# A change to a kernel

A Trainium2 kernel in raw Bass. Each change is traced through the code before it is run; then its result is given, and at the end why.

## The inputs

The reference program's inputs, by name, type and shape:

~~~text
x: float32 [32, 128, 256]
ctx_1024: float32 [32, 128, 256]
mask_BxS2_ik0: int32 [32, 128]
g_xattn: float32 [2]
g_ffn: float32 [2]
L0_xattn_W_Q: float32 [256, 256]
L0_xattn_b_Q: float32 [256]
L0_xattn_W_K: float32 [256, 256]
L0_xattn_b_K: float32 [256]
L0_xattn_W_V: float32 [256, 256]
L0_xattn_b_V: float32 [256]
L0_xattn_W_O: float32 [256, 256]
L0_xattn_b_O: float32 [256]
L0_ffn_router_w: float32 [256, 8]
L0_ffn_router_b: float32 [8]
L0_ffn_W1: float32 [8, 256, 1024]
L0_ffn_b1: float32 [8, 1024]
L0_ffn_W2: float32 [8, 1024, 256]
L0_ffn_b2: float32 [8, 256]
L1_xattn_Wq: float32 [256, 256]
L1_xattn_Wk: float32 [256, 256]
L1_xattn_Wv: float32 [256, 256]
L1_ffn_router_w: float32 [8, 256]
L1_ffn_w_gate: float32 [8, 512, 256]
L1_ffn_w_up: float32 [8, 512, 256]
L1_ffn_w_down: float32 [8, 256, 512]
~~~

## The kernel

This version passes the check below. Parts that the changes do not touch are left out, as marked.

~~~python
from contextlib import ExitStack
import numpy as np
import concourse.bass as bass
from concourse import mybir
F32 = mybir.dt.float32
F32R = mybir.dt.float32r
I32 = mybir.dt.int32
U32 = mybir.dt.uint32
ACT = mybir.ActivationFunctionType
ALU = mybir.AluOpType
AX = mybir.AxisListType
B, S, D, NH, DK = 32, 128, 256, 16, 16
T = B * S
E = 8
F0, F1 = 1024, 512
G = 4
NG = B // G
TS = 256
REG = T + TS
NT = (2 * T - E) // TS + E
ROW = D + 2
ROWS = (D + 1, D + 2)
W0N = 2 * F0 + 8 * D + 8
W1N = 2 * 2 * F1 + 4 * D
EPS = 1e-5
JIT = 0.02
# ... lines 27 to 34 stand in the diff
C_IOTA = 512
C_REG = C_IOTA + 32
C_LT = C_REG + 32
# ... lines 38 to 41 left out
def constants():
# ... lines 43 to 55 left out
    c[:, C_PAD + D] = 4 * T
    return c
class Mark:
    def __init__(self, sem, keys, step=1):
        self.sem, self.step, self.n = sem, step, 0
        self.keys = [k if isinstance(k, tuple) else (k,) for k in keys]
# ... lines 62 to 64 left out
    def __call__(self, *key):
        assert self.keys[self.n] == key, (self.sem.name, key, self.keys[self.n])
# ... lines 67 to 71 left out
    def up(self):
        self.n += 1
        return self.sem, 1
# ... lines 75 to 80 left out
    def wait_ge(self, sem, n):
        if n > self.been.get(sem.name, 0):
            self.eng.wait_ge(sem, n)
            self.been[sem.name] = n
class Part:
    def __init__(self, g, lo, hi):
        self.g, self.lo, self.hi, self.n, self.key = g, lo, hi, hi - lo, (g, lo)
        self.js, self.bs = slice(lo, hi), slice(g * G + lo, g * G + hi)
        self.e0 = 16 * g + 4 * hi + 9
        late = g >= NG - 2
        self.lt = (self.e0 + 4, self.e0 + 5)
# ... lines 92 to 104 stand in the diff
def program(nc, A):
    ctx = ExitStack()
    with ctx:
        def sb(name, shape, dt=F32):
            return ctx.enter_context(nc.sbuf_tensor(name, shape, dt))
        def mark(name, keys, step=1):
            return Mark(ctx.enter_context(nc.semaphore(name)), keys, step)
# ... lines 112 to 114 left out
        ys_d = [nc.dram_tensor("ys_scr", (2 * T, D), F32, kind="Internal").ap(), A["out"].rearrange("b s d -> (b s) d")]
        cst = sb("cst", [128, NC_])
        X = sb("X", [128, B, D])
        KXR = sb("KXR", [128, 2 * 4096], F32R)
        PTR = sb("PTR", [128, 4096], F32R)
        VA = sb("VA", [128, 3, 2, VC])
        OS = sb("OS", [128, 512])
        WR = sb("WR", [128, 4, 2, 2, D], F32R)
        QR = sb("QR", [128, 2, 2, 2, 512], F32R)
# ... lines 124 to 143 left out
        rs = sb("rs", [128, 2, 4, G])
        rsi = sb("rsi", [128, 2, 2, G], I32)
# ... lines 146 to 169 left out
        KX = KXR[:, :].rearrange("p (r z m h k) -> p r z m h k", r=2, z=2, m=2, h=8)
        KXF = KXR[:, :].bitcast(F32).rearrange("p (r n) -> p r n", r=2)
        XS = [QR[:, r, :, 0, :] for r in range(2)]
        WH = KXR[:, 0:4096]
        WL = KXR[:, 4096:8192]
        HS = [v.rearrange("p (z f n) -> p z f n", z=2, f=8) for v in (PTR[:, 0:4096], WR[:, :, :, :, :].rearrange("p w z t n -> p (w z t n)"))]
        XT = PTR[:, 0:2048].rearrange("p (z t n) -> p z t n", z=2, t=2)
        CT = PTR[:, 2048:4096].rearrange("p (z t n) -> p z t n", z=2, t=2)
# ... lines 178 to 180 left out
        KT = U1[:, 0:4096].bitcast(F32R).rearrange("p (r b z m k) -> p r b z m k", r=2, b=G, z=2, m=2)
# ... lines 182 to 184 left out
        CX = U2[:, 2048:4096].rearrange("p (r t n) -> p r t n", r=2, t=2)
# ... lines 186 to 193 left out
        yo = U4[:, 4 * ROW:4 * ROW + 4 * D].rearrange("p (r a d) -> p r a d", r=2, a=2)
        PS = [ctx.enter_context(nc.psum_tensor(f"ps{i}", [128, 512], F32)) for i in range(8)]
        SB_, PTB, OB, BK, BO_, HBK, YB, XB = PS[0:3], PS[3:5], PS[5], PS[6], PS[7], PS[0:4], PS[4:6], PS[6:8]
# ... lines 197 to 199 left out
        def xr(g):
            return XR if g < NG - 1 else XR2
        LL = range(2)
        units = [(L, i) for L in LL for i in range(NU)]
        bats = [(L, b) for L in LL for b in range(B)]
        gt2 = [(L, g, t) for L in LL for g in range(NG) for t in range(2)]
        grps = [(L, g) for L in LL for g in range(NG)]
        prts = [(L,) + p.key for L in LL for p in PARTS]
        prt2 = [k + (t,) for k in prts for t in range(2)]
        tiles = [(L, i) for L in LL for i in range(NT)]
        NFs = (8, 4)
        hid = [(L, i, q) for L in LL for i in range(NT) for q in range(4)]
        tile2 = [(L, i, a) for L in LL for i in range(NT) for a in range(2)]
        d_ws = [mark(f"d_ws{n}", [0], 16) for n in range(4)]
        d_bq, d_cst, d_small = mark("d_bq", [0], 16), mark("d_cst", [0], 16), mark("d_small", range(5), 16)
# ... lines 215 to 221 stand in the diff
        d_fw = [mark(f"d_fw{n}", tiles, 16) for n in range(4)]
        d_b1 = [mark(f"d_b1{r}", [i for i in range(NT) if i % 2 == r], 16) for r in range(2)]
# ... lines 224 to 229 left out
        s_kz = mark("s_kz", [(L, r) for L in LL for r in range(2)])
# ... lines 231 to 235 left out
        m_s, m_t, m_av = (mark(n, units) for n in ("m_s", "m_t", "m_av"))
        m_xt, m_q, m_k, m_v = (mark(n, gt2) for n in ("m_xt", "m_q", "m_k", "m_v"))
        m_o, a_o = mark("m_o", bats), mark("a_o", bats)
        m_ot, m_op = mark("m_ot", range(B)), mark("m_op", range(B))
        m_lt, m_lg, m_rk = mark("m_lt", prt2), mark("m_lg", prts), mark("m_rk", prts)
# ... lines 241 to 247 stand in the diff
        p_mf, v_mk = mark("p_mf", range(NG)), mark("v_mk", range(NG))
        v_on, v_xup = mark("v_on", bats), mark("v_xup", bats)
# ... lines 250 to 257 left out
        m_h, a_h, a_hh, v_h = mark("m_h", hid), mark("a_h", hid), mark("a_hh", hid), mark("v_h", hid)
        v_hm = mark("v_hm", [k[1:] for k in hid if k[0] == 1])
        m_dn, v_y = mark("m_dn", tile2), mark("v_y", [k for k in tile2 if k[0] == 0])
        a_y = mark("a_y", [k for k in tile2 if k[0] == 1])
        m_y = (v_y, a_y)
        a_w = [mark(f"a_w{n}", tiles) for n in range(4)]
        v_w1, v_w2, p_w0, p_w3 = (mark(n, tiles) for n in ("v_w1", "v_w2", "p_w0", "p_w3"))
        l_w = (p_w0, v_w1, v_w2, p_w3)
        v_c, p_c = chain("v_c"), chain("p_c")
        def w_cols(L, wb, n):
            nf, o2 = NFs[L], (2 * F0, 4 * F1)[L]
# ... lines 269 to 299 left out
        before, place = {}, {}
        for L in LL:
# ... lines 302 to 306 left out
            for n in range(2):
                place[L, "k", 0, n] = place[L, "q", 0, n] = (BK, BO_)[n]
                place[L, "v", 0, n] = SB_[n]
                place[L, "xt", 0, n] = (SB_[2], PTB[0])[n]
        pt_place, pt_before, turns = {}, {}, []
        for s in range(FIRST, LAST):
            if 0 <= s < NU:
                turns.append((("p", s), a_pt, s))
            if (b := bat(s, 6)) is not None:
                turns.append((("o", b), v_on, b))
        for n, (use, _, _) in enumerate(turns):
            pt_place[use] = PTB[n % 2]
# ... lines 319 to 323 left out
                w.wait_ge(*empty[L, n])
        def bank_free(w, *use):
# ... lines 326 to 332 stand in the diff
            w.wait_ge(*v_on[L, B - 1])
            w.wait_ge(*a_v[L, NG - 1, 1])
            w.wait_ge(*v_rk[(L,) + PARTS[-1].key])
            w.wait_ge(*v_lg[(L,) + PARTS[-1].key])
            if L == 0:
                w.wait_ge(*v_xup[0, B - 1])
        def experts_out(w, L):
            w.wait_ge(*m_dn[L, NT - 1, 1])
            w.wait_ge(*m_y[L][L, NT - 1, 1])
            w.wait_ge(*v_h[L, NT - 1, 3])
# ... lines 343 to 345 left out
        def three(e, o, left, right, first, done):
            (wh, wl), (xh, xl) = left, right
            e.matmul(o, wh, xh, start=first, stop=False)
            e.matmul(o, wh, xl, start=False, stop=False)
            return e.matmul(o, wl, xh, start=False, stop=done)
        def pe_proj(e, L, bank, wi, src, m):
            ms = slice(m * 128, m * 128 + 128)
            for t in range(2):
                ins = three(e, bank[:, :], (WR[:, wi, 0, t, ms], WR[:, wi, 1, t, ms]), (src[:, 0, t], src[:, 1, t]), t == 0, t == 1)
# ... lines 355 to 366 left out
        def pe_key(e, w, L, g, m):
            w.wait_ge(*s_wl[L, 1])
            w.wait_ge(*ct_low(L, g))
            pe_proj(e, L, place[L, "k", g, m], 1, CT, m).then_inc(*m_k(L, g, m))
        def pe_value(e, w, L, g, h):
            w.wait_ge(*s_wl[L, 2])
            for j in range(2):
                bs = slice((2 * h + j) * 128, (2 * h + j + 1) * 128)
                for t in range(2):
                    ins = three(e, place[L, "v", g, h][:, j * 256:(j + 1) * 256], (CT[:, 0, t, bs], CT[:, 1, t, bs]),
                                (WR[:, 2, 0, t], WR[:, 2, 1, t]), t == 0, t == 1)
            ins.then_inc(*m_v(L, g, h))
        def pe_first(e, w, L):
            if L == 0:
                w.wait_ge(*s_kz[0, 0])
                for n in range(WARM):
                    e.matmul(PTB[1][:, :], KXR[:, 0:128], KXR[:, 0:512], start=True, stop=True)
            for m in range(2):
# ... lines 385 to 390 stand in the diff
                w.wait_ge(*v_k[L, 0, m])
                pe_query(e, w, L, 0, m)
        def pe_attention(e, w, L):
            pe_first(e, w, L)
            for s in range(FIRST, LAST):
# ... lines 396 to 402 left out
                if 0 <= s + 4 < NU:
                    i = s + 4
                    b, m, z = i // 4, (i // 2) % 2, i % 2
                    g, j, bank = b // G, b % G, SB_[i % 3]
# ... lines 407 to 413 stand in the diff
                    kh, kl = (KX[:, b % 2, p, m, 4 * z:4 * z + 4, :].rearrange("p h k -> p (h k)") for p in range(2))
                    ins = three(e, bank[:, :], (QR[:, g % 2, 0, m, js], QR[:, g % 2, 1, m, js]), (kh, kl), True, L == 0)
# ... lines 416 to 419 left out
                    ins.then_inc(*m_s(L, i))
                if (b := bat(s, 6)) is not None:
# ... lines 422 to 427 left out
                for name, at, project in (("xt", X0, pe_turn), ("q", Q0, pe_query), ("k", K0, pe_key), ("v", V0, pe_value)):
                    for n in range(2):
                        if (g := grp(s, at[n])) is not None:
# ... lines 431 to 488 left out
        def pe_turn_x(e, w, L, i):
            bank = XB[i % 2]
            w.wait_ge(*d_fx[i % 2][L, i])
            if i >= 2:
                w.wait_ge(*v_x[L, i - 2])
            for t in range(2):
                for a in range(2):
                    ins = e.transpose(bank[:, t * 256 + a * 128:t * 256 + (a + 1) * 128], xt[:, i % 2, a, t * 128:(t + 1) * 128], ident)
            ins.then_inc(*m_x(L, i))
        def pe_up(e, w, L, i):
            w.wait_ge(*v_x[L, i])
            for q in range(4):
                w.wait_ge(*l_w[q // 2][L, i])
                if i:
                    w.wait_ge(*(v_h[1, i - 1, q] if L else a_h[0, i - 1, q]))
                for z in range(2):
                    f = q if L else 2 * q + z
                    for t in range(2):
                        c = t * (F0, F1)[L] + f * 128 + z * L * 2 * F1
                        ins = three(e, HBK[q][:, z * 256:z * 256 + 256], (WH[:, c:c + 128], WL[:, c:c + 128]),
                                    (XS[i % 2][:, 0, t * 256:t * 256 + 256], XS[i % 2][:, 1, t * 256:t * 256 + 256]), t == 0, t == 1)
                ins.then_inc(*m_h(L, i, q))
        def pe_down(e, w, L, i):
            nf, o2 = NFs[L], (2 * F0, 4 * F1)[L]
            if i:
                w.wait_ge(*m_y[L][L, i - 1, 1])
            for f in range(nf):
                w.wait_ge(*v_h[L, i, f if L else f // 2])
                w.wait_ge(*l_w[2 + 2 * f // nf][L, i])
                for a in range(2):
                    hs, c = slice(a * 128, a * 128 + 128), o2 + f * D
# ... lines 520 to 539 stand in the diff
                w.wait_ge(*s_wq[L])
            e.activation(WR[:, i, 0], WS[:, i], ACT.Copy).then_inc(*s_wh(L, i))
        def act_context(e, w, L, g):
# ... lines 543 to 545 left out
            e.activation(CT[:, 0], CX[:, g % 2], ACT.Copy).then_inc(*a_ct(L, g))
# ... lines 547 to 551 left out
        def act_query(e, w, L, g, m):
            w.wait_ge(*m_q[L, g, m])
            if g >= 2:
                w.wait_ge(*m_s[L, 16 * (g - 1) - 1])
# ... lines 556 to 561 left out
            ins.then_inc(*a_q(L, g, m))
        def act_key(e, w, L, g, m):
            w.wait_ge(*m_k[L, g, m])
# ... lines 565 to 571 stand in the diff
            else:
                ins = e.activation(KT[:, g % 2, :, 0, m], bank4, ACT.Copy)
            ins.then_inc(*a_k(L, g, m))
        def act_value(e, w, L, g, h):
            n = 2 * g + h
            w.wait_ge(*m_v[L, g, h])
            w.wait_ge(*s_va[0])
# ... lines 579 to 584 stand in the diff
                act_context(e, w, 0, 0)
                act_weight(e, w, 0, 0)
                act_weight(e, w, 0, 2)
            else:
                w.wait_ge(*m_dn[0, NT - 1, 1])
                act_context(e, w, 1, 0)
            for m in range(2):
# ... lines 592 to 597 stand in the diff
                act_query(e, w, L, 0, m)
            if L == 0:
                act_weight(e, w, 0, 3)
                w.wait_ge(*d_small[4])
                e.activation(th[:, :], gt[:, :], ACT.Tanh).then_inc(*s_th(0))
        def act_attention(e, w, L):
            act_first(e, w, L)
            for s in range(FIRST, LAST):
                if (b := bat(s, 6)) is not None:
# ... lines 607 to 635 left out
                for p in PARTS:
# ... lines 637 to 644 left out
                    if s == p.lt[1]:
# ... lines 646 to 648 left out
                        e.activation(xr(g)[:, 1, js, 0:D], xr(g)[:, 0, js, 0:D], ACT.Copy).then_inc(*a_xr(*k))
# ... lines 650 to 662 left out
        def act_w(e, w, L, i, n):
            w.wait_ge(*d_fw[n][L, i])
            if i:
                w.wait_ge(*(m_h[L, i - 1, 2 * n + 1] if n < 2 else m_dn[L, i - 1, n - 2]))
            e.activation(w_cols(L, WH, n), w_raw(L, n), ACT.Copy).then_inc(*a_w[n](L, i))
        def act_turn_x(e, w, L, i):
            w.wait_ge(*m_x[L, i])
            if i >= 2:
                w.wait_ge(*m_h[L, i - 2, 3])
# ... lines 672 to 681 stand in the diff
            w.wait_ge(*m_h[L, i, q])
            if i >= 2:
                w.wait_ge(*v_h[L, i - 2, q])
# ... lines 685 to 692 left out
        def act_hidden_high(e, w, L, i, q):
            r = i % 2
            w.wait_ge(*(v_hm[i, q] if L else a_h[0, i, q]))
            if i >= 2:
                w.wait_ge(*m_dn[L, i - 2, 1])
            if L == 0:
                ins = e.activation(HS[r][:, 0, 2 * q:2 * q + 2], HB[:, r, 2 * q:2 * q + 2], ACT.Copy)
            else:
                ins = e.activation(HS[r][:, 0, q], HBK[q][:, 256:512], ACT.Copy)
            ins.then_inc(*a_hh(L, i, q))
        def act_experts(e, w, L):
            for x in range(1, 4):
                pad(e, w, L, x)
            w.wait_ge(*m_s[L, NU - 1])
            act_w(e, w, L, 0, 0)
# ... lines 708 to 714 stand in the diff
                if i:
                    act_w(e, w, L, i - 1, 3)
                for q in range(4):
# ... lines 718 to 723 left out
                        act_hidden_high(e, w, 1, i, q - 1)
                    if q == 0 and i and i + 1 < NT:
# ... lines 726 to 733 stand in the diff
            act_w(e, w, L, NT - 1, 3)
            if L == 0:
                w.wait_ge(*m_dn[0, NT - 2, 1])
# ... lines 737 to 741 left out
        def dve_rsqrt_start(e, w, r, js):
            v = rs[:, r, 0, js]
            w.wait_ge(*v_c.now)
            e.tensor_scalar(v, mv[:, r, js, 1], EPS, None, ALU.add).then_inc(*v_c.up())
            w.wait_ge(*v_c.now)
# ... lines 747 to 752 stand in the diff
                cur = y if k else rsi[:, r, 1, js].bitcast(F32)
                w.wait_ge(*c.now)
                e.tensor_tensor(a, cur, cur, ALU.mult).then_inc(*c.up())
                w.wait_ge(*c.now)
                e.tensor_tensor(b, a, v, ALU.mult).then_inc(*c.up())
                w.wait_ge(*c.now)
                e.tensor_scalar(b, b, -0.5, 1.5, ALU.mult, ALU.add).then_inc(*c.up())
                w.wait_ge(*c.now)
                ins = e.tensor_tensor(y, cur, b, ALU.mult)
                if k < n[-1]:
                    ins.then_inc(*c.up())
            return ins
        def dve_turn(e, w, L, g, t):
            w.wait_ge(*a_xt[L, g, t])
            e.tensor_tensor(XT[:, 1, t], place[L, "xt", g, t][:, :], XT[:, 0, t].bitcast(F32), ALU.subtract).then_inc(*v_xt(L, g, t))
        def dve_query(e, w, L, g, m):
            w.wait_ge(*a_q[L, g, m])
            hi, lo, bank = QR[:, g % 2, 0, m].bitcast(F32), QR[:, g % 2, 1, m], place[L, "q", g, m]
            if L == 0:
                ins = e.scalar_tensor_tensor(lo, bank[:, :], bqk[:, 0, m:m + 1], hi, ALU.add, ALU.subtract)
# ... lines 773 to 775 left out
        def dve_key(e, w, L, g, m):
            w.wait_ge(*a_k[L, g, m])
            bank4 = place[L, "k", g, m][:, :].rearrange("p (b k) -> p b k", b=G)
            hi, lo = KT[:, g % 2, :, 0, m].bitcast(F32), KT[:, g % 2, :, 1, m]
# ... lines 780 to 783 left out
            ins.then_inc(*v_k(L, g, m))
        def dve_rests(e, w, L, s):
# ... lines 786 to 789 left out
            if L == 0 and (b := bat(s, 8)) is not None:
                w.wait_ge(*a_ot[b])
                oh, ol = (OT[:, b % 2, z].rearrange("p t n -> p (t n)") for z in range(2))
                e.tensor_tensor(ol, place[0, "ot", b][:, 0:256], oh.bitcast(F32), ALU.subtract).then_inc(*v_ot(b))
            if L == 0 and (b := bat(s, 10)) is not None:
                w.wait_ge(*m_op[b])
                w.wait_ge(*p_xb[b])
                e.scalar_tensor_tensor(X[:, b], place[0, "op", b][:, 0:256], th[:, 0:1], X[:, b], ALU.mult, ALU.add).then_inc(*v_xup(0, b))
# ... lines 798 to 822 left out
        def dve_sel(e, w, L, p):
# ... lines 824 to 831 left out
            e.tensor_tensor(SEL[:, js], MM[:, 0, js], MM[:, 1, js], ALU.add).then_inc(*v_sel(L, *p.key))
        def dve_gates(e, w, L, p):
            k, js, n = (L,) + p.key, p.js, p.n
            if L == 0:
                e.tensor_tensor(rt[:, 0, js, 0], m8[:, js, 1], m8[:, js, 0], ALU.subtract).then_inc(*v_ga1(*k))
                return
            e.tensor_scalar(rt[:, 0, js], LG[:, js], -1.0, None, ALU.mult).then_inc(*v_c.up())
# ... lines 839 to 841 left out
            for z in range(2):
                vb = m8[:, js, z:z + 1].to_broadcast([128, n, E])
                a, f = rt[:, 1 + 3 * z, js], rt[:, 2 + 3 * z, js]
                e.tensor_tensor(a, LG[:, js], vb, ALU.subtract).then_inc(*v_c.up())
                e.tensor_tensor(f, rt[:, 0, js], vb, ALU.max).then_inc(*v_c.up())
                w.wait_ge(*v_c.now)
                e.tensor_scalar(f, f, -JIT, None, ALU.mult).then_inc(*v_c.up())
# ... lines 849 to 854 left out
                else:
                    ins.then_inc(*v_ga1(*k))
                    e.scalar_tensor_tensor(f, MM[:, 0, js], 0.0, f, ALU.is_equal, ALU.mult).then_inc(*v_c.up())
        def dve_gates2(e, w, L, p):
            k, js = (L,) + p.key, p.js
            w.wait_ge(*a_gx[k])
            if L == 0:
                e.tensor_scalar(rt[:, 2, js, 0], rt[:, 1, js, 0], 1.0, None, ALU.add).then_inc(*v_c.up())
# ... lines 863 to 865 left out
                e.tensor_tensor(GA[:, 0, 1, p.bs], GA[:, 0, 0, p.bs], rt[:, 1, js, 0], ALU.mult).then_inc(*v_c.up())
                return
            for z in range(2):
                f, x_ = rt[:, 2 + 3 * z, js], rt[:, 3 + 3 * z, js]
                e.tensor_tensor(x_, x_, f, ALU.mult).then_inc(*v_c.up())
                w.wait_ge(*v_c.now)
                e.tensor_reduce(rt[:, 7, js, z], x_, AX.X, ALU.add).then_inc(*v_c.up())
                w.wait_ge(*v_c.now)
                e.reciprocal(GA[:, 1, z, p.bs], rt[:, 7, js, z]).then_inc(*v_c.up())
        def dve_rank(e, w, L, p):
# ... lines 876 to 879 left out
            e.tensor_scalar(gt_, GA[:, L, :, p.bs], th[:, 2 + L:3 + L], None, ALU.mult).then_inc(*v_ga(*k))
            w.wait_ge(*v_rk[k])
            for j in range(p.n):
                b = p.bs.start + j
                w.wait_ge(*v_c.now)
                e.tensor_tensor(CR[:, b + 1], CR[:, b], RK[:, 1, j], ALU.add).then_inc(*v_c.up())
        def dve_rows(e, w, L, p):
            k, js, n = (L,) + p.key, p.js, p.n
            w.wait_ge(*v_c.now)
            e.tensor_tensor(PX[:, js], RK[:, 0, 0:n], CR[:, p.bs], ALU.add).then_inc(*v_c.up())
            w.wait_ge(*v_c.now)
            e.tensor_tensor(PX[:, js], PX[:, js], cst[:, C_REG:C_REG + n * E].rearrange("p (g e) -> p g e", g=n), ALU.add).then_inc(*v_c.up())
            w.wait_ge(*v_c.now)
            for z in range(2):
                e.tensor_tensor(PM[:, z, js], MM[:, z, js], PX[:, js], ALU.mult).then_inc(*v_c.up())
            w.wait_ge(*v_c.now)
            e.tensor_reduce(PF[:, :, js], PM[:, :, js, :], AX.X, ALU.add).then_inc(*v_c.up())
# ... lines 897 to 900 left out
        def dve_weight(e, w, L, i):
            w.wait_ge(*s_wh[L, i])
            e.tensor_tensor(WR[:, i, 1], WS[:, i], WR[:, i, 0].bitcast(F32), ALU.subtract).then_inc(*s_wl(L, i))
        def dve_scale_query_weight(e, w, L):
            w.wait_ge(*(d_w2[2] if L else d_ws[0][0]))
            e.tensor_scalar(WS[:, 0], WS[:, 0], -0.25, None, ALU.mult).then_inc(*s_wq(L))
        def dve_add_rows(e, w, b):
            w.wait_ge(*d_yl[b % 3][b])
            e.scalar_tensor_tensor(X[:, b], YL[:, b % 3, 0], GT[:, 0, b:b + 1], X[:, b], ALU.mult, ALU.add).then_inc(*v_c.up())
            w.wait_ge(*v_c.now)
            e.scalar_tensor_tensor(X[:, b], YL[:, b % 3, 1], GT[:, 1, b:b + 1], X[:, b], ALU.mult, ALU.add).then_inc(*v_yl(b))
# ... lines 912 to 919 left out
        def dve_norm(e, w, L, g, n):
# ... lines 921 to 926 left out
            for j in (2 * n, 2 * n + 1):
                ins = e.tensor_scalar(XN[:, j], X[:, g * G + j], mv[:, 0, j, 0:1], rs[:, 0, 1, j:j + 1], ALU.subtract, ALU.mult)
            if n:
                ins.then_inc(*v_ln1(L, g))
        def dve_mask(e, w, g):
            w.wait_ge(*p_mf[g])
            if g >= 2:
# ... lines 934 to 942 stand in the diff
                dve_rsqrt_start(e, w, 0, slice(0, G)).then_inc(*v_st1(0, 0))
                w.wait_ge(*d_bq[0])
                e.tensor_scalar(bqk[:, 0, :], bqk[:, 0, :], -0.25, None, ALU.mult).then_inc(*s_bq(0))
                dve_weight(e, w, 0, 0)
                dve_weight(e, w, 0, 2)
# ... lines 948 to 955 stand in the diff
                for b in range(G):
                    dve_add_rows(e, w, b)
# ... lines 958 to 964 stand in the diff
                dve_turn(e, w, L, 0, n)
            for m in range(2):
                dve_query(e, w, L, 0, m)
            if L == 0:
                dve_weight(e, w, 0, 3)
                w.wait_ge(*d_cst[0])
                e.tensor_scalar(IR[:, :], ident, NEG_L, None, ALU.mult).then_inc(*s_ir(0))
            e.memset(CR[:, 0], 0.0).then_inc(*v_c.up())
        def dve_attention(e, w, L):
            dve_first(e, w, L)
            for s in range(FIRST, LAST):
                if 0 <= s + 3 < NU:
                    i = s + 3
                    w.wait_ge(*m_s[L, i])
# ... lines 979 to 981 left out
                if (b := bat(s, 7)) is not None:
# ... lines 983 to 990 left out
                    e.tensor_tensor(ON[:, b % 2].rearrange("p (h d) -> p h d", h=NH), o[:, :, 0:16],
                                    rec[:, b % 2, :, None].to_broadcast([128, NH, 16]), ALU.mult).then_inc(*v_on(L, b))
                    if L == 1:
                        w.wait_ge(*v_on[1, b])
                        e.scalar_tensor_tensor(X[:, b], ON[:, b % 2], th[:, 1:2], X[:, b], ALU.mult, ALU.add).then_inc(*v_xup(1, b))
# ... lines 996 to 999 left out
                for j in range(G):
                    if (g := grp(s, -2 + j)) is not None:
                        dve_stats(e, w, L, g * G + j)
                if (g := grp(s, 2)) is not None:
                    dve_rsqrt_start(e, w, 0, slice(0, G)).then_inc(*v_st1(L, g))
                for n in range(2):
                    if (g := grp(s, 4 + n)) is not None:
                        dve_norm(e, w, L, g, n)
                if L == 1 and (g := grp(s, 6)) is not None:
# ... lines 1009 to 1012 left out
                if L == 0 and s == 2:
                    w.wait_ge(*s_bomm[0])
                    e.tensor_tensor(bo[:, :], bo[:, :], place[0, "bo", 0][:, 0:D], ALU.add).then_inc(*v_c.up())
                    w.wait_ge(*v_c.now)
                    w.wait_ge(*s_th[0])
                    e.tensor_scalar(bo[:, :], bo[:, :], th[:, 0:1], None, ALU.mult).then_inc(*s_bov(0))
                for p in PARTS:
                    k = (L,) + p.key
                    if s == p.e0:
# ... lines 1022 to 1028 stand in the diff
                            w.wait_ge(*p_ct[L, NG - 1])
                            w.wait_ge(*a_ct[L, NG - 1])
                        elif p.lo == 0 and p.g:
                            w.wait_ge(*d_sc[(p.g - 1) % 2][L, p.g - 1, 0, 1, G - 1])
                            w.wait_ge(*m_lt[L, p.g - 1, 0, 1])
                        mid = (p.lo + p.hi) // 2
                        for j in (range(p.lo, mid), range(mid, p.hi))[s - p.e0 - 2]:
                            ins = e.tensor_scalar(xr(p.g)[:, 0, j, 0:D], X[:, p.g * G + j], mv[:, 1, j, 0:1], rs[:, 1, 1, j:j + 1], ALU.subtract, ALU.mult)
# ... lines 1037 to 1059 left out
        def dve_lists(e, w, L):
            w.wait_ge(*v_c.now)
            e.tensor_tensor(tl[:, 3], CR[:, B], cst[:, C_REG:C_REG + E], ALU.add).then_inc(*v_c.up())
# ... lines 1063 to 1065 left out
            e.tensor_scalar(tli[:, 0], n, float(TS - 1), None, ALU.add).then_inc(*v_c.up())
# ... lines 1067 to 1069 left out
            e.tensor_scalar(tl[:, 0], tli[:, 1], -1.0, 0.0, ALU.add, ALU.max).then_inc(*v_c.up())
            w.wait_ge(*v_c.now)
            e.tensor_tensor(tlm[:, :, :], tl[:, 0:1, :].to_broadcast([128, E, E]), lt, ALU.mult).then_inc(*v_c.up())
            w.wait_ge(*v_c.now)
            e.tensor_reduce(tl[:, 1], tlm[:, :, :], AX.X, ALU.add).then_inc(*v_c.up())
            w.wait_ge(*v_c.now)
            e.tensor_scalar(tl[:, 2], tl[:, 1], -1.0, None, ALU.add).then_inc(*v_c.up())
# ... lines 1077 to 1082 left out
            e.tensor_reduce(tv[:, 1], tge[:, :, :], AX.X, ALU.add).then_inc(*v_c.up())
            w.wait_ge(*v_c.now)
            e.tensor_tensor(tge[:, :, :], tge[:, :, :], tl[:, 0:1, :].to_broadcast([128, NT - E, E]), ALU.mult).then_inc(*v_c.up())
            w.wait_ge(*v_c.now)
            e.tensor_reduce(tv[:, 2], tge[:, :, :], AX.X, ALU.add).then_inc(*v_c.up())
            w.wait_ge(*v_c.now)
            e.tensor_tensor(tv[:, 3], tv[:, 0], tv[:, 2], ALU.subtract).then_inc(*v_c.up())
            w.wait_ge(*v_c.now)
            e.tensor_scalar(tv[:, 2], tv[:, 1], float(REG), float(TS), ALU.mult, ALU.add).then_inc(*v_c.up())
            w.wait_ge(*v_c.now)
            e.scalar_tensor_tensor(tv[:, 3], tv[:, 3], float(TS), tv[:, 2], ALU.mult, ALU.add).then_inc(*v_c.up())
            w.wait_ge(*v_c.now)
            e.tensor_scalar(su[:, :], ti, tl[:, 2, E - 1:E], float(4 * T), ALU.is_gt, ALU.mult).then_inc(*v_c.up())
# ... lines 1096 to 1098 left out
        def low_w(e, w, L, i, n):
            w.wait_ge(*a_w[n][L, i])
            hi = w_cols(L, WH, n).bitcast(F32)
            e.tensor_tensor(w_cols(L, WL, n), w_raw(L, n), hi, ALU.subtract).then_inc(*l_w[n](L, i))
        def dve_turn_x(e, w, L, i):
            w.wait_ge(*a_x[L, i])
            e.tensor_tensor(XS[i % 2][:, 1], XB[i % 2][:, :], XS[i % 2][:, 0].bitcast(F32), ALU.subtract).then_inc(*v_x(L, i))
            if i >= 4:
                w.wait_ge(*d_fy[i % 2][L, i - 4, 1])
                if L == 1:
                    w.wait_ge(*a_y[L, i - 4, 1])
            if L == 1:
                e.tensor_copy(xg[:, i % 4], xt[:, i % 2, :, D + 1]).then_inc(*v_c.up())
            if i < E or L == 0:
                ins = e.tensor_copy(xi[:, i % 4], xt[:, i % 2, :, D])
            else:
                if i == E:
                    w.wait_ge(*v_tl[L])
# ... lines 1117 to 1127 stand in the diff
            high, low = HS[i % 2][:, 0].bitcast(F32), HS[i % 2][:, 1]
            if L == 0:
                ins = e.tensor_tensor(low[:, 2 * q:2 * q + 2], HB[:, i % 2, 2 * q:2 * q + 2], high[:, 2 * q:2 * q + 2], ALU.subtract)
            else:
                ins = e.tensor_tensor(low[:, q], HBK[q][:, 256:512], high[:, q], ALU.subtract)
            ins.then_inc(*v_h(L, i, q))
        def dve_gated(e, w, i, q):
            w.wait_ge(*a_h[1, i, q])
            up = HBK[q][:, 256:512]
            e.tensor_tensor(up, HB[:, i % 2, q], up, ALU.mult).then_inc(*v_hm(i, q))
# ... lines 1138 to 1144 stand in the diff
                if L == 0 and i == NT - 4:
                    dve_scale_query_weight(e, w, 1)
                for q in range(4):
# ... lines 1148 to 1152 left out
                        dve_hidden(e, w, 0, i, q)
                    if q == 0 and i and i + 1 < NT:
# ... lines 1155 to 1162 stand in the diff
            if L == 0:
                dve_y(e, w, NT - 2)
# ... lines 1165 to 1167 left out
        def pool_context(e, w, L, g):
            w.wait_ge(*a_ct[L, g])
            e.tensor_tensor(CT[:, 1], CX[:, g % 2], CT[:, 0].bitcast(F32), ALU.subtract).then_inc(*p_ct(L, g))
        def pool_rsqrt(e, w, L, g):
            w.wait_ge(*v_st1[L, g])
            rsqrt_steps(e, w, p_c, 0, slice(0, G), (0, 1, 2)).then_inc(*p_rs1(L, g))
        def pool_mask(e, w, g):
# ... lines 1175 to 1177 left out
            e.tensor_scalar(MF, MI, -NEG_R, NEG_R, ALU.mult, ALU.add).then_inc(*p_mf(g))
        def pool_attention(e, w, L):
# ... lines 1180 to 1190 stand in the diff
                if (g := grp(s, -2)) is not None:
                    pool_context(e, w, L, g)
                if (g := grp(s, 2)) is not None:
                    pool_rsqrt(e, w, L, g)
                if L == 1 and (g := grp(s, 5)) is not None:
                    pool_mask(e, w, g)
                if L == 0 and (b := bat(s, 6)) is not None:
                    w.wait_ge(*s_bov[0])
                    w.wait_ge(*v_ln1[0, b // G])
                    e.tensor_tensor(X[:, b], X[:, b], bo[:, :], ALU.add).then_inc(*p_xb(b))
                for p in PARTS:
                    k, g = (L,) + p.key, p.g
                    if s == p.e0 and g < NG - 1:
                        w.wait_ge(*v_rs2[k])
                        rsqrt_steps(e, w, p_c, 1, p.js, (0, 1, 2)).then_inc(*p_rs2(*k))
                    if s == p.e0 + (4 if g < NG - 1 else 0):
                        if g < NG - 1:
                            w.wait_ge(*v_xr[k])
                        for z in range(2):
                            k0 = C_TOK + (0, z)[L == 0] * B
                            tok = cst[:, k0 + p.bs.start:k0 + p.bs.stop]
                            ins = e.tensor_scalar(xr(g)[:, z, p.js, D:D + 1].rearrange("p g o -> p (g o)"), tok, 1.0, None, ALU.mult)
                        ins.then_inc(*p_tok(*k))
                    for n, (z, j) in enumerate((z, j) for z in range(2) for j in range(p.lo, p.hi)):
                        if s == p.scatter + n // 2:
# ... lines 1216 to 1218 left out
                            e.indirect_dma_start(xs_d[L], bass.IndirectOffsetOnAxis(ap=PI[:, g % 2, z, j:j + 1], axis=0),
                                                 xr(g)[:, z, j, 0:ROWS[L]], None).then_inc(*d_sc[g % 2](L, g, p.lo, z, j))
# ... lines 1221 to 1227 stand in the diff
            for a in range(2):
                w.wait_ge(*m_y[L][L, i, a])
# ... lines 1230 to 1232 left out
                else:
                    ins = e.indirect_dma_start(ys_d[1], at, yo[:, r, a, :], None, bounds_check=T - 1, oob_is_err=False, compute_op=ALU.add)
# ... lines 1235 to 1252 left out
        def sp_fetch(e, w, L, i, n, v):
            if i:
                w.wait_ge(*l_w[n][L, i - 1])
            src = A[("wpack0", "wpack1")[L]][bass.ds(v, 1)].rearrange("e p n -> p (e n)")
            e.dma_start(w_raw(L, n), w_cols(L, src, n)).then_inc(*d_fw[n](L, i))
        def sp_fetch_b1(e, w, i, v):
            if i >= 2:
                w.wait_ge(*a_h[0, i - 2, 3])
            e.dma_start(b1s[:, i % 2], A["wpack0"][bass.ds(v, 1)].rearrange("e p n -> p (e n)")[:, 2 * F0 + 8 * D:W0N]).then_inc(*d_b1[i % 2](i))
# ... lines 1262 to 1279 left out
        def sp_load_x(e, g):
            e.dma_start(X[:, g * G:(g + 1) * G, :], xin[:, g * G:(g + 1) * G, :]).then_inc(*d_x[g](g))
        def sp_context(e, w, L, g):
            if g >= 2:
                w.wait_ge(*ct_low(L, g - 2))
            e.dma_start(CX[:, g % 2], A["ctx_t"].rearrange("(t p) n -> p t n", p=128)[:, :, g * 512:(g + 1) * 512]).then_inc(*d_ctx[g % 2](L, g))
# ... lines 1286 to 1289 left out
                        .rearrange("p (b s) -> p b s", b=G)).then_inc(*d_mi(g))
        def sp_rows(e, w, b):
# ... lines 1292 to 1307 stand in the diff
                sp_context(e, w, 0, 0)
                sp_load_x(e, 0)
# ... lines 1310 to 1314 left out
                for n, (dst, src) in enumerate((
                        (gt[:, 0:2], A["g_xattn"].partition_broadcast(128)), (gt[:, 2:4], A["g_ffn"].partition_broadcast(128)),
# ... lines 1317 to 1333 stand in the diff
        def sp_attention(e, w, L):
# ... lines 1335 to 1345 stand in the diff
                        if (g := grp(s, -6 + j)) is not None:
                            sp_rows(e, w, g * G + j)
                    if s >= 26 and (s - 26) % 16 == 0 and (s - 26) // 16 < NG:
                        g = (s - 26) // 16
# ... lines 1350 to 1365 stand in the diff
                w.wait_ge(*m_ot[B - 1])
            for i in range(2):
# ... lines 1368 to 1374 left out
            for i in range(NT):
                if L == 0 and i == 2:
                    sp_ahead(e)
                    for g in range(2):
                        sp_context(e, w, 1, g)
# ... lines 1380 to 1397 left out
        def _(e):
# ... lines 1399 to 1403 left out
            w.wait_ge(*d_out[NG - 1])
# ... lines 1405 to 1463 left out
~~~

## The check

Each version is built for the chip and then run in the instruction-level simulator with its race detector on. The run must end, and the outputs must be finite and agree with the reference within bounds. A version can fail by a data race, a semaphore race, a deadlock, NaN or inf, wrong values, a read of memory that it has not written, or a refusal by the build. The simulator fills memory that was never written with NaN and refuses most reads of bytes that still belong to an earlier tile.

## Change 1, to the kernel above

~~~diff
--- before.py
+++ after.py
@@ -27,8 +27,7 @@
 MAGIC = 0x5F3759DF
 NEG_L, NEG_R = 320000.0, 3125.0
 NPB, NPT = 3, 3
-WARM = 12
-WARM2 = 40
+WARM, WARM1, WARM2 = 8, 28, 48
 VC = NH * 17 + 16
 SHIFT = ((0, 0, 0, 0), (0, 0, 0, 0))
 C_ID, C_UT, C_ONE, C_CAUS = 0, 128, 256, 384
@@ -92,13 +91,15 @@
         self.e1 = self.e0 + 6
         (self.max, self.index, self.sel, self.gates, self.exp, self.gates2, self.rk, self.rank, self.rows, self.scatter) = (
             self.e1 + k for k in ((1, 1, 1, 1, 1, 2, 2, 3, 3, 3) if late else (1, 2, 2, 3, 3, 4, 3, 4, 5, 6)))
-PARTS = [Part(g, 0, G) for g in range(NG - 1)] + [Part(NG - 1, 0, G - 1), Part(NG - 1, G - 1, G)]
+PARTS = [Part(g, 0, G) for g in range(NG - 1)] + [Part(NG - 1, 0, G // 2), Part(NG - 1, G // 2, G)]
 NU = 4 * B
 FIRST, LAST = -8, 148
 X0, Q0, K0, V0 = (6, 7), (8, 9), (0, 1), (10, 11)
 def grp(s, k):
     g, m = divmod(s - k + 16, 16)
     return g if m == 0 and 0 < g < NG else None
+def key_queue(L, b):
+    return 2 if (L, b) == (1, 0) else b % 2
 def bat(s, k):
     b, m = divmod(s - k, 4)
     return b if m == 0 and 0 <= b < B else None
@@ -215,7 +216,7 @@
         d_x = [mark(f"d_x{g}", [g], 16) for g in range(NG)]
         d_ctx = [mark(f"d_ctx{r}", [k for k in grps if k[1] % 2 == r], 16) for r in range(2)]
         d_mi = mark("d_mi", range(NG), 16)
-        d_k = [mark(f"d_k{r}", [(L, b, h) for L, b in bats if b % 2 == r for h in range(8)], 16) for r in range(2)]
+        d_k = [mark(f"d_k{r}", [(L, b, h) for L, b in bats if key_queue(L, b) == r for h in range(8)], 16) for r in range(3)]
         d_yl = [mark(f"d_yl{r}", [b for b in range(B) if b % 3 == r], 16) for r in range(3)]
         d_out = mark("d_out", range(NG), 16)
         d_sc = [mark(f"d_sc{r}", [(L,) + p.key + (z, j) for L in LL for p in PARTS if p.g % 2 == r for z in range(2) for j in range(p.lo, p.hi)], 16) for r in range(2)]
@@ -241,7 +242,7 @@
         v_mx, a_p, a_pt = (mark(n, units) for n in ("v_mx", "a_p", "a_pt"))
         a_xt, v_xt, a_q, v_q, a_k, v_k, a_v = (mark(n, gt2) for n in ("a_xt", "v_xt", "a_q", "v_q", "a_k", "v_k", "a_v"))
         a_ct, v_st1 = (mark(n, grps) for n in ("a_ct", "v_st1"))
-        p_ct, v_ct = mark("p_ct", [k for k in grps if k != (1, 0)]), mark("v_ct", [(1, 0)])
+        p_ct, v_ct = mark("p_ct", [k for k in grps if k[1]]), mark("v_ct", [(0, 0), (1, 0)])
         v_ln1 = mark("v_ln1", grps)
         p_rs1 = mark("p_rs1", [k for k in grps if k != (1, 0)])
         p_rs2 = mark("p_rs2", [k for k in prts if k[1] < NG - 1])
@@ -326,7 +327,7 @@
             if use in before:
                 w.wait_ge(*before[use])
         def ct_low(L, g):
-            return (v_ct if (L, g) == (1, 0) else p_ct)[L, g]
+            return (p_ct if g else v_ct)[L, g]
         def banks_out(w, L):
             w.wait_ge(*a_p[L, NU - 1])
             w.wait_ge(*a_pt[L, NU - 1])
@@ -385,6 +386,10 @@
                 pe_key(e, w, L, 0, m)
             for h in range(2):
                 pe_value(e, w, L, 0, h)
+            if L == 1:
+                w.wait_ge(*v_h[0, NT - 1, 3])
+                for n in range(WARM1):
+                    e.matmul(PTB[0][:, :], WR[:, 1, 0, 0, 0:128], WR[:, 1, 0].rearrange("p t n -> p (t n)"), start=True, stop=True)
             for t in range(2):
                 pe_turn(e, w, L, 0, t)
             for m in range(2):
@@ -407,7 +412,7 @@
                     w.wait_ge(*v_q[L, g, 1])
                     if i < 2:
                         w.wait_ge(*a_v[L, 0, i])
-                    w.wait_ge(*d_k[b % 2][L, b, 7])
+                    w.wait_ge(*d_k[key_queue(L, b)][L, b, 7])
                     if i >= 3:
                         w.wait_ge(*a_p[L, i - 3])
                     js = slice(j * 128, j * 128 + 128)
@@ -520,20 +525,29 @@
                     ins = three(e, YB[a][:, 0:D], (HS[i % 2][:, 0, f, hs], HS[i % 2][:, 1, f, hs]), (WH[:, c:c + D], WL[:, c:c + D]), f == 0, f == nf - 1)
                 if f % (nf // 2) == nf // 2 - 1:
                     ins.then_inc(*m_dn(L, i, 2 * f // nf))
+        def pe_down_last(e, w, L):
+            i, nf, o2 = NT - 1, NFs[L], (2 * F0, 4 * F1)[L]
+            w.wait_ge(*m_y[L][L, i - 1, 1])
+            for a in range(2):
+                for f in range(nf):
+                    w.wait_ge(*v_h[L, i, f if L else f // 2])
+                    w.wait_ge(*l_w[2 + 2 * f // nf][L, i])
+                    hs, c = slice(a * 128, a * 128 + 128), o2 + f * D
+                    ins = three(e, YB[a][:, 0:D], (HS[i % 2][:, 0, f, hs], HS[i % 2][:, 1, f, hs]), (WH[:, c:c + D], WL[:, c:c + D]), f == 0, f == nf - 1)
+                ins.then_inc(*m_dn(L, i, a))
         def pe_experts(e, w, L):
             banks_out(w, L)
             for n in range(WARM2):
                 e.matmul(SB_[2][:, :], QR[:, 0, 0, 0, 0:128], QR[:, 1, 0, 0, :], start=True, stop=True)
-            pe_turn_x(e, w, L, 0)
+            for i in range(2):
+                pe_turn_x(e, w, L, i)
             for i in range(NT):
                 if i and i + 1 < NT:
                     pe_turn_x(e, w, L, i + 1)
                 pe_up(e, w, L, i)
-                if i == 0:
-                    pe_turn_x(e, w, L, 1)
                 if i:
                     pe_down(e, w, L, i - 1)
-            pe_down(e, w, L, NT - 1)
+            pe_down_last(e, w, L)
         def act_weight(e, w, L, i):
             w.wait_ge(*(d_w2[2] if L else d_ws[i][0]))
             if i == 0:
@@ -565,7 +579,7 @@
             bank4 = place[L, "k", g, m][:, :].rearrange("p (b k) -> p b k", b=G)
             if g >= 2 and m == 0:
                 for b in range((g - 1) * G - 2, (g - 1) * G):
-                    w.wait_ge(*d_k[b % 2][L, b, 7])
+                    w.wait_ge(*d_k[key_queue(L, b)][L, b, 7])
             if L == 0:
                 w.wait_ge(*s_bq[0])
                 ins = e.activation(KT[:, g % 2, :, 0, m], bank4, ACT.Identity, bias=bqk[:, 1, m:m + 1])
@@ -579,6 +593,16 @@
             if n >= 3:
                 w.wait_ge(*m_av[L, 8 * (n - 3) + 7])
             e.activation(VA[:, n % 3, :, 0:NH * 17].rearrange("p b (h d) -> p b h d", d=17)[:, :, :, 0:16], place[L, "v", g, h][:, :].rearrange("p (b h d) -> p b h d", b=2, h=NH), ACT.Copy).then_inc(*a_v(L, g, h))
+        def keys(e, w, L, b):
+            g, j, v = b // G, b % G, b % 2
+            w.wait_ge(*v_k[L, g, 1])
+            w.wait_ge(*s_kz[L, v])
+            if b >= 2:
+                w.wait_ge(*m_s[L, 4 * (b - 2) + 3])
+            for h in range(8):
+                hs = slice(16 * h, 16 * h + 16)
+                e.dma_start(KX[hs, v, :, :, h, :].rearrange("p z m k -> p (z m) k").bitcast(F32),
+                            KT[hs, g % 2, j].rearrange("p z m k -> p (z m) k").bitcast(F32)).then_inc(*d_k[key_queue(L, b)](L, b, h))
         def act_first(e, w, L):
             if L == 0:
                 act_weight(e, w, 0, 1)
@@ -592,6 +616,8 @@
                 act_key(e, w, L, 0, m)
             for h in range(2):
                 act_value(e, w, L, 0, h)
+            if L == 1:
+                keys(e, w, 1, 0)
             for n in range(2):
                 act_turn(e, w, L, 0, n)
             for m in range(2):
@@ -672,10 +698,10 @@
             e.activation(XS[i % 2][:, 0], XB[i % 2][:, :], ACT.Copy).then_inc(*a_x(L, i))
         def act_y(e, w, i):
             w.wait_ge(*v_xi[1, i])
-            w.wait_ge(*m_dn[1, i, 1])
             if i >= 2:
                 w.wait_ge(*d_fy[i % 2][1, i - 2, 1])
             for a in range(2):
+                w.wait_ge(*m_dn[1, i, a if i == NT - 1 else 1])
                 e.activation(yo[:, i % 2, a], YB[a][:, 0:D], ACT.Copy, scale=xg[:, i % 4, a:a + 1]).then_inc(*a_y(1, i, a))
         def act_hidden(e, w, L, i, q):
             r = i % 2
@@ -708,7 +734,8 @@
             act_w(e, w, L, 0, 1)
             w.wait_ge(*m_t[L, NU - 1])
             w.wait_ge(*m_av[L, NU - 1])
-            act_turn_x(e, w, L, 0)
+            for i in range(2):
+                act_turn_x(e, w, L, i)
             for i in range(NT):
                 if L == 1 and i >= 2:
                     act_y(e, w, i - 2)
@@ -726,8 +753,6 @@
                         act_turn_x(e, w, L, i + 1)
                 if L == 1:
                     act_hidden_high(e, w, 1, i, 3)
-                if i == 0:
-                    act_turn_x(e, w, L, 1)
                 if i + 1 < NT:
                     act_w(e, w, L, i + 1, 1)
                 act_w(e, w, L, i, 2)
@@ -747,6 +772,16 @@
             e.tensor_scalar(rsi[:, r, 0, js], v.bitcast(I32), 1, None, ALU.arith_shift_right).then_inc(*v_c.up())
             w.wait_ge(*v_c.now)
             return e.tensor_scalar(rsi[:, r, 1, js], rsi[:, r, 0, js], -1.0, float(MAGIC), ALU.mult, ALU.add)
+        def dve_rsqrt(e, w, r, js):
+            v, y, a, b = (rs[:, r, i, js] for i in range(4))
+            for k in range(3):
+                cur = y if k else rsi[:, r, 1, js].bitcast(F32)
+                w.wait_ge(*v_c.now)
+                e.tensor_tensor(a, cur, cur, ALU.mult).then_inc(*v_c.up())
+                w.wait_ge(*v_c.now)
+                e.scalar_tensor_tensor(b, a, -0.5, v, ALU.mult, ALU.mult).then_inc(*v_c.up())
+                w.wait_ge(*v_c.now)
+                e.scalar_tensor_tensor(y, b, 1.5, cur, ALU.add, ALU.mult).then_inc(*v_c.up())
         def rsqrt_steps(e, w, c, r, js, n):
             v, y, a, b = (rs[:, r, i, js] for i in range(4))
             for k in n:
@@ -934,9 +969,13 @@
                 w.wait_ge(*m_s[1, 16 * (g - 1) - 1])
             ca = cst[:, None, C_CAUS:C_CAUS + 128].to_broadcast([128, G, 128])
             e.tensor_tensor(MK[:, g % 2], MF, ca, ALU.add).then_inc(*v_mk(g))
+        def dve_context(e, w, L):
+            w.wait_ge(*a_ct[L, 0])
+            e.tensor_tensor(CT[:, 1], CX[:, 0], CT[:, 0].bitcast(F32), ALU.subtract).then_inc(*v_ct(L, 0))
         def dve_first(e, w, L):
             if L == 0:
                 dve_weight(e, w, 0, 1)
+                dve_context(e, w, 0)
                 dve_scale_query_weight(e, w, 0)
                 for b in range(G):
                     dve_stats(e, w, 0, b)
@@ -948,8 +987,7 @@
                 for m in range(2):
                     dve_key(e, w, 0, 0, m)
             else:
-                w.wait_ge(*a_ct[1, 0])
-                e.tensor_tensor(CT[:, 1], CX[:, 0], CT[:, 0].bitcast(F32), ALU.subtract).then_inc(*v_ct(1, 0))
+                dve_context(e, w, 1)
                 for m in range(2):
                     dve_key(e, w, 1, 0, m)
                 dve_mask(e, w, 0)
@@ -958,7 +996,7 @@
                     dve_stats(e, w, 1, b)
                 dve_rsqrt_start(e, w, 0, slice(0, G)).then_inc(*v_st1(1, 0))
                 w.wait_ge(*v_st1[1, 0])
-                rsqrt_steps(e, w, v_c, 0, slice(0, G), (0, 1, 2)).then_inc(*v_c.up())
+                dve_rsqrt(e, w, 0, slice(0, G))
             for n in range(2):
                 dve_norm(e, w, L, 0, n)
             for n in range(2):
@@ -1022,7 +1060,7 @@
                         dve_rsqrt_start(e, w, 1, p.js).then_inc(*v_rs2(*k))
                         if p.g == NG - 1:
                             w.wait_ge(*v_rs2[k])
-                            rsqrt_steps(e, w, v_c, 1, p.js, (0, 1, 2)).then_inc(*v_c.up())
+                            dve_rsqrt(e, w, 1, p.js)
                     if s in (p.e0 + 2, p.e0 + 3):
                         w.wait_ge(*(p_rs2[k] if p.g < NG - 1 else v_c.now))
                         if p.g == NG - 1 and p.lo == 0:
@@ -1117,11 +1155,11 @@
                 ins = e.tensor_scalar(xi[:, i % 4], xt[:, i % 2, :, D], su[:, i - E:i - E + 1], None, ALU.add)
             ins.then_inc(*v_xi(L, i))
         def dve_y(e, w, i):
-            w.wait_ge(*m_dn[0, i, 1])
             w.wait_ge(*d_b2[i % 2][i])
             if i >= 2:
                 w.wait_ge(*d_fy[i % 2][0, i - 2, 1])
             for a in range(2):
+                w.wait_ge(*m_dn[0, i, a if i == NT - 1 else 1])
                 e.tensor_tensor(yo[:, i % 2, a], YB[a][:, 0:D], b2s[:, i % 2], ALU.add).then_inc(*v_y(0, i, a))
         def dve_hidden(e, w, L, i, q):
             w.wait_ge(*a_hh[L, i, q])
@@ -1138,7 +1176,8 @@
         def dve_experts(e, w, L):
             dve_lists(e, w, L)
             low_w(e, w, L, 0, 1)
-            dve_turn_x(e, w, L, 0)
+            for i in range(2):
+                dve_turn_x(e, w, L, i)
             for i in range(NT):
                 if L == 0 and i >= 2:
                     dve_y(e, w, i - 2)
@@ -1155,8 +1194,6 @@
                         dve_turn_x(e, w, L, i + 1)
                 if L == 1:
                     dve_hidden(e, w, 1, i, 3)
-                if i == 0:
-                    dve_turn_x(e, w, L, 1)
                 if i + 1 < NT:
                     low_w(e, w, L, i + 1, 1)
                 low_w(e, w, L, i, 2)
@@ -1180,11 +1217,11 @@
             if L == 1:
                 w.wait_ge(*m_dn[0, NT - 1, 1])
                 pool_mask(e, w, 0)
-            for r in range(2):
-                e.memset(KXF[:, r], 0.0).then_inc(*s_kz(L, r))
+            e.memset(KXF[:, 0], 0.0).then_inc(*s_kz(L, 0))
             if L == 0:
                 e.memset(VA[:, :, :, :], 1.0).then_inc(*s_va(0))
-                pool_context(e, w, 0, 0)
+            e.memset(KXF[:, 1], 0.0).then_inc(*s_kz(L, 1))
+            if L == 0:
                 pool_rsqrt(e, w, 0, 0)
                 w.wait_ge(*d_cst[0])
             for s in range(FIRST, LAST):
@@ -1221,7 +1258,7 @@
         def pool_y(e, w, L, i):
             r = i % 2
             w.wait_ge(*v_xi[L, i])
-            if i:
+            if L == 1 and i:
                 w.wait_ge(*d_fy[1 - r][L, i - 1, 1])
             elif L == 1:
                 w.wait_ge(*d_out[NG - 1])
@@ -1292,16 +1329,6 @@
             if b >= 3:
                 w.wait_ge(*v_yl[b - 3])
             e.dma_start(YL[:, b % 3], ys_d[0].rearrange("(k b p) d -> p b k d", k=2, p=128)[:, b]).then_inc(*d_yl[b % 3](b))
-        def sp_keys(e, w, L, b):
-            g, j, v = b // G, b % G, b % 2
-            w.wait_ge(*v_k[L, g, 1])
-            w.wait_ge(*s_kz[L, v])
-            if b >= 2:
-                w.wait_ge(*m_s[L, 4 * (b - 2) + 3])
-            for h in range(8):
-                hs = slice(16 * h, 16 * h + 16)
-                e.dma_start(KX[hs, v, :, :, h, :].rearrange("p z m k -> p (z m) k").bitcast(F32),
-                            KT[hs, g % 2, j].rearrange("p z m k -> p (z m) k").bitcast(F32)).then_inc(*d_k[v](L, b, h))
         def sp_first(e, w, L):
             if L == 0:
                 e.dma_start(WS[:, 1], A["w_qkvo"][:, 1]).then_inc(*d_ws[1](0))
@@ -1317,17 +1344,17 @@
                         (bo[:, :], A["L0_xattn_b_O"].partition_broadcast(128)), (rw[:, :, :, :], A["rw"]),
                         (rb[:, :], A["L0_ffn_router_b"].partition_broadcast(128)))):
                     e.dma_start(dst, src).then_inc(*d_small(n))
+                sp_load_x(e, 1)
+                sp_context(e, w, 0, 1)
                 for b in range(2):
-                    sp_keys(e, w, 0, b)
+                    keys(e, w, 0, b)
             else:
                 w.wait_ge(*v_h[0, NT - 1, 3])
                 sp_mask(e, w, 0)
                 experts_out(w, 0)
-                for b in range(3):
+                for b in range(4):
                     sp_rows(e, w, b)
-                sp_keys(e, w, 1, 0)
-                sp_rows(e, w, 3)
-                sp_keys(e, w, 1, 1)
+                keys(e, w, 1, 1)
         def sp_ahead(e):
             for n, name in enumerate(("Wq", "Wk", "Wv")):
                 e.dma_start(WS[:, n], A["L1_xattn_" + name].rearrange("(t p) n -> p t n", p=128)).then_inc(*d_w2(n))
@@ -1335,11 +1362,11 @@
             sp_first(e, w, L)
             for s in range(FIRST, LAST):
                 if (g := grp(s, -4)) is not None:
-                    if (L, g) != (1, 1):
+                    if g != 1:
                         sp_context(e, w, L, g)
                     if L == 1:
                         sp_mask(e, w, g)
-                if L == 0 and (g := grp(s, -8)) is not None:
+                if L == 0 and (g := grp(s, -8)) is not None and g != 1:
                     sp_load_x(e, g)
                 if L == 1:
                     for j in range(G):
@@ -1350,16 +1377,16 @@
                         w.wait_ge(*v_xup[1, (g + 1) * G - 1])
                         e.dma_start(oview[:, g * G:(g + 1) * G, :], X[:, g * G:(g + 1) * G, :]).then_inc(*d_out(g))
                 if (b := bat(s, -8)) is not None and b >= 2:
-                    sp_keys(e, w, L, b)
+                    keys(e, w, L, b)
                 if s == 121:
                     for b in (B - 2, B - 1):
-                        w.wait_ge(*d_k[b % 2][L, b, 7])
+                        w.wait_ge(*d_k[key_queue(L, b)][L, b, 7])
                     for n in range(4):
                         sp_fetch(e, w, L, 0, n, 0)
         def sp_experts(e, w, L):
             pad(e, w, L, 0)
             for g in (NG - 2, NG - 1):
-                lo = 0 if g < NG - 1 else G - 1
+                lo = 0 if g < NG - 1 else PARTS[-1].lo
                 w.wait_ge(*d_sc[g % 2][L, g, lo, 1, G - 1])
             w.wait_ge(*v_xup[L, B - 1])
             if L == 0:
~~~

### Trace

1. Inventory, in diff order.
   - Constants: `WARM, WARM1, WARM2 = 8, 28, 48`.
   - `PARTS`: the last group splits 0:2 and 2:4.
   - `key_queue` and a third `d_k` semaphore.
   - `p_ct`/`v_ct` keys and `ct_low`.
   - `pe_first`: 28 matmuls into `PTB[0]` (PS[3]) reading WR.
   - `d_k` waits renamed in PE, ACT and SP.
   - `pe_down_last`: loop order, YB banks PS[4], PS[5], `m_dn`.
   - Second `turn_x` hoisted on PE, ACT and DVE: XB[1] = PS[7], XS[1] in QR.
   - `keys` shared; (1,0) issued from ACT.
   - `act_y`, `dve_y`: per-half `m_dn` wait.
   - `dve_rsqrt` fused; `dve_context` for layer 0.
   - Pool: memset order; `pool_context(0,0)` removed.
   - `pool_y`: layer 0 loses the `d_fy` wait.
   - SP: X group 1, context 1, and rows 3 moved.

2. Parts. `e0 = 16*g + 4*hi + 9` gives 129 and 137 for g = 7; it was 133 and 137. For hi = 4, `e1` = 143, rows and scatter 146. Four scatters (z, j) use `n // 2` = 0, 1, so s = 146, 147, and `LAST` = 148 excludes neither. For 0:2, `mid` = 1 and each normalising step has one j; for 2:4, `mid` = 3. Rank runs at 138 for the first part and 146 for the second, so `CR[:, b + 1]` stays in batch order. SP now waits `d_sc[1][L, 7, 2, 1, 3]`, which exists since `PARTS[-1].lo` = 2 and is the last key of that part. X for b = 29 is updated in layer 0 in DVE's step s = 4*29+10+1 = 127, before 129. Group 6 normalises at 123 and 124, so rewriting `rs[:, 1]` at 129 follows on DVE.

3. Key semaphores. `d_k[2]` has keys (1,0,0..7), so `d_k[2][1,0,7]` is 128, all eight DMAs from ACT. `d_k[0]` goes from (0,30,h) to (1,2,h). Could (1,2) share a count with a DMA in flight? (0,30) was awaited at s = 121, and (1,2) waits `m_s[L, 3]`. All three printed users call `key_queue`. The counts are sound.

4. `keys(e, w, 1, 0)` on ACT reads KT high parts written by ACT itself. Program order alone would not cover that, but `w.wait_ge(*v_k[L, g, 1])` follows DVE's waits on `a_k` for both m. It also waits `s_kz[1,0]`. Pool reaches that after `m_dn[0,38,1]` and `pool_mask`, whose input SP sends after `v_h[0,38,3]`. DVE's keys need only `a_ct` and `a_k`, both already issued by ACT. No cycle appears.

5. Context 0 of layer 0. Old writer Pool, new writer DVE, announced by `v_ct(0,0)`. `ct_low(0,0)` gives that mark to PE and to SP's reload for g = 2. DVE waits `a_ct[0,0]`; ACT issues it before `act_weight(e, w, 0, 0)`, the one that waits `s_wq`, which DVE gives afterwards. So there is no circular wait. `pool_context` remains for g > 0, matching the keys `k[1]`.

6. Warm matmuls in layer 1. PS[3] was HBK[3]; its last reader is ACT for tile 38, `a_h`, which precedes `a_hh` and `v_h[0,38,3]`, waited for here. The next use, xt turn 1, is on PE. WR[:, 1, 0] was ordered by `s_wl[1,1]` in `pe_key`. Tile 38 is even, so its HS is PTR, not WR. The [128, 512] view and 128 stationary columns are legal.

7. `pe_down_last`. NT = 8184//256 + 8 = 39. For a = 0, PE fills PS[4] over all f, then raises `m_dn(L,38,0)`; for a = 1 it fills PS[5]. DVE (or ACT in layer 1) reads PS[4] meanwhile. The Trainium skill's PSUM page makes collisions a matter of bank and quadrant, and the banks differ. The start wait `m_y[37,1]` frees both. `act_w` asks only for `m_dn` up to i = 37, so the old meaning of half 0 is not needed for 38.

8. Hoisted turn 1. PE writes PS[7] after `banks_out`. XS[1][:, 0] is QR[:, 1, 0, 0], also the moving operand of the 48 warm matmuls. ACT writes it only after `m_x[L,1]`, raised by a later PE instruction, and matmuls complete in program order. Mark order 0, 1, 2 holds because the loop starts at i = 1 with tile 2. The fetch of `xt` 1 lies in lines left out.

9. `dve_rsqrt`: b = (a*-0.5)*v, y = (b+1.5)*cur, which is cur*(1.5 - 0.5*v*cur²). It matches the old step, and each dependent step waits `v_c.now`. In `dve_first` and in group 7, `v_st1`/`v_rs2` is awaited first.

10. SP and Pool starts. X group 1 has its own columns. CX slot 1 is loaded early; layer 1 already loads both slots right after WS in `sp_ahead`. The U2 aliases are partly left out. The memsets of KXF touch separate halves, each with its own `s_kz`.

11. `pool_y`, layer 0: is anything else ordering tile i against i-1? `dve_y` waits `d_fy[i%2][0, i-2, 1]`, protecting yo and the semaphore count; `dve_turn_x` waits i-4 for xi. Between 37 and 38 nothing printed does. Normal tiles write distinct rows of `ys_scr`, by plain copy, so no sum is lost. The remaining case is surplus tiles. `su` adds 4T only for layer 1, which suggests that a surplus tile repeats an earlier one. The lines that choose its row, 1077 to 1082, are left out. If repeated, the adjacent writes hit the same DRAM rows with equal bytes: values stay right, yet two writes are unordered, since the skill's DMA page grants no order within a queue.

12. The same removal affects layer 0's end: with the chain gone, Pool no longer waits for tile 37 before it issues tile 38. Whether `experts_out` waits both parities is in lines 343 to 345, left out. No fault can be claimed there.

13. Weighing. Bank uses, key counts, fused arithmetic and the split scatter close on printed lines. The riskiest new access is layer 0's scatter beside its predecessor. For distinct rows, `dve_y`'s wait on `d_fy` of i-2 closes buffer reuse, and the plain write needs no order. A data race over repeated rows, or over tile 37, is the one serious alternative. The printed lines do not establish it, so a pass is expected with real doubt.

Verdict before the run: it passes the check (chance of passing: 60 in 100).

### Result

The version failed with a data race.

~~~text
RaceCondition: Single-core race (core 0)
WRITE(ys_scr) without proper synchronization with prior op WRITE(ys_scr) that updates d_fy1 to 560, but this WRITE only waited on d_fy1 >= 544. Both are SDMA packets (numbered per (queue, engine) ring, over the whole run, in the order their producers registered them): prior is packet #134 on SWDGE queue 0 (qPoolDynamic) engine 0; current is packet #136 on SWDGE queue 0 (qPoolDynamic) engine 0: same ring (engine 0), but no packet from #134 up to (not including) #136 carries DMB or WB, and a bit on the later packet itself orders nothing before it. Remedy: DMB or WB on the earlier packet (or one  [cut]
Prior Instruction I-7955 :  PL DMACopy out=[dt.float32@ys_scr_set:[[256, 8192], [1, 256]]] in=[dt.float32@U4_set+1544:[[2060, 128], [1, 256]], dt.int32@xi_set+6:[[8, 128], [1, 1]], R[Pool_val_8191_7953]] queue=qPoolDynamic mode=Copy oob_is_err=False cce_op=AluOpType.bypass single_packet=False ant_dge_precooked=False  update:S[d_fy1]+=16
Current Instruction I-7968 :  PL DMACopy out=[dt.float32@ys_scr_set:[[256, 8192], [1, 256]]] in=[dt.float32@U4_set+1032:[[2060, 128], [1, 256]], dt.int32@xi_set:[[8, 128], [1, 1]], R[Pool_val_8191_7966]] queue=qPoolDynamic mode=Copy oob_is_err=False cce_op=AluOpType.bypass single_packet=False ant_dge_precooked=False  update:S[d_fy0]+=16
~~~

## Trying a fix

Step 11 found it. `d_fy1` at 560 is tile 35, half 0; the current write, reading `yo` at 1032, is tile 36, half 0; 544 is only tile 33. A repair needs the wait on tile i-1 wherever surplus tiles can occur: from 2 * T // TS = 32.

~~~diff
--- before.py
+++ after.py
@@ -1259,5 +1259,5 @@
             r = i % 2
             w.wait_ge(*v_xi[L, i])
-            if L == 1 and i:
+            if i and (L == 1 or i >= 2 * T // TS):
                 w.wait_ge(*d_fy[1 - r][L, i - 1, 1])
             elif L == 1:
~~~

At least 32 tiles carry rows, so a surplus tile has index 32 or more and now waits for both halves of its predecessor; older tiles follow through the waits in `dve_y` and the chain. Tile 38 again waits for tile 37. Tiles 1 to 31 keep the removed wait, safe if their rows are distinct, as the first report at tile 36 suggests. No mark or count changes. The main risk is a fault in layer 1's new start, which this race stopped short of. Chance of passing: 77 in 100.

The patched version passed the check.

The pass confirms that the wait removes the reported race in this run; the patched version was not run on a chip. Layer 0's tiles 32 to 38 give up the overlap with their predecessors, and some of them may be real tiles. That surplus tiles start at 32 or later rests partly on left-out lines. "Tiles 1 to 31 keep the removed wait" should read that they still lack it. The other hunks passed only together.

## Why change 1 failed

The deciding rule is stated by the message and by the Trainium skill's page on DMA bandwidth and descriptors: one ring does not order two writes, and a completion wait does. Before the change, `if i:` made Pool wait for both halves of tile i-1 in either layer before it issued tile i.

On a chip the order is equally absent. If the repeated tile uses the same rows and expert, both writes carry equal bytes and the result likely survives. The lines that choose them are not printed, so harm is not settled; not run.

The trace in hindsight. Step 13 went wrong. It rightly limited "the plain write needs no order" to distinct rows, but it set the repeated rows of step 11 aside as not established and forecast a pass. The check runs a race detector and counts a data race as a failure; equal bytes do not excuse it.

The printed code pointed there. `NT = (2 * T - E) // TS + E` is 39, a worst-case count, while 8192 routed rows can fill as few as 32 tiles. In layer 0 `if i < E or L == 0:` copies the row index without `su`, so surplus tiles are not sent out of bounds there; only layer 1 adds `float(4 * T)`. Unless the rows that such a tile fetches are themselves marked out of bounds, its writes land on rows of `ys_scr`, possibly ones that an earlier tile writes.

Step 11 named the gap only "Between 37 and 38", which is true but too narrow; it lay between every adjacent pair in layer 0. Step 12's possible loss of order for tile 37 at the layer's end is gone from the patched version, where tile 38 waits for tile 37.

To carry over. When a change drops a completion wait between DMA writes to one tensor, check whether two of them can touch the same bytes, padding or surplus tiles included, with no other wait to order them. Equal data or a shared queue does not order those writes.
